# A change to a kernel

A Trainium2 kernel in Tile. Each change is traced through the code before it is run; then its result is given, and at the end why.

## The inputs

From the reference program:

~~~python
kernel_name = 'mk_sandwich_d1_jaxref_r4_e9ebc0'
_drawn_inputs = setup_inputs
def setup_inputs(seed: int=0):
    np.random.seed(seed)
    _w = jnp.asarray
    def _L0_attn_setup():
        import jax, jax.numpy as jnp
        import numpy as np
        B, S, HIDDEN = (2, 512, 1024)
        TP = 2
        PART = HIDDEN // TP
        NUM_HEADS = 16 // TP
        HEAD_DIM = PART // NUM_HEADS
        MASKED_BIAS = -10000.0
        key = jax.random.key(seed)
        k_x, k_wq, k_bq, k_wo, k_bo = jax.random.split(key, 5)
        x = jax.random.normal(k_x, (B, S, HIDDEN), dtype=jnp.float32)
        w_qkv = jax.random.normal(k_wq, (3 * PART, HIDDEN), dtype=jnp.float32) * 0.02
        b_qkv = jax.random.normal(k_bq, (3 * PART,), dtype=jnp.float32) * 0.02
        w_o = jax.random.normal(k_wo, (HIDDEN, PART), dtype=jnp.float32) * 0.02
        b_o = jax.random.normal(k_bo, (HIDDEN,), dtype=jnp.float32) * 0.02
        return {'x': x, 'w_qkv': w_qkv, 'b_qkv': b_qkv, 'w_o': w_o, 'b_o': b_o}
    _L0_attn_in = _L0_attn_setup()
    def _L0_ffn_setup():
        import jax, jax.numpy as jnp
        import numpy as np
        RANKS = (8, 16, 32, 64)
        TOPK = 1
        SCALING = 1.0 / 4
        key = jax.random.key(seed)
        ks = jax.random.split(key, 7)
        D_IN, D_OUT, MAX_R, N_RANKS = (1024, 1024, 64, len(RANKS))
        B_, S_ = (4, 512)
        return {'hidden_states': jax.random.normal(ks[0], (B_, S_, D_IN), jnp.float32), 'W': jax.random.normal(ks[1], (D_OUT, D_IN), jnp.float32) * 0.02, 'b': jax.random.normal(ks[2], (D_OUT,), jnp.float32) * 0.02, 'A': jax.random.normal(ks[3], (MAX_R, D_IN), jnp.float32) * 0.02, 'B': jnp.zeros((D_OUT, MAX_R), jnp.float32) + jax.random.normal(ks[4], (D_OUT, MAX_R), jnp.float32) * 0.02, 'gate_w': jax.random.normal(ks[5], (N_RANKS, D_IN), jnp.float32) * 0.02, 'gate_b': jax.random.normal(ks[6], (N_RANKS,), jnp.float32) * 0.02}
    _L0_ffn_in = _L0_ffn_setup()
    _d = {'L0_attn_x': _L0_attn_in['x'], 'L0_attn_w_qkv': _L0_attn_in['w_qkv'], 'L0_attn_b_qkv': _L0_attn_in['b_qkv'], 'L0_attn_w_o': _L0_attn_in['w_o'], 'L0_attn_b_o': _L0_attn_in['b_o'], 'L0_ffn_W': _L0_ffn_in['W'], 'L0_ffn_b': _L0_ffn_in['b'], 'L0_ffn_A': _L0_ffn_in['A'], 'L0_ffn_B': _L0_ffn_in['B'], 'L0_ffn_gate_w': _L0_ffn_in['gate_w'], 'L0_ffn_gate_b': _L0_ffn_in['gate_b']}
    _x0 = _d['L0_attn_x']
    _d['L0_attn_x'] = jax.random.normal(jax.random.fold_in(jax.random.key(seed), 1), (8, 512, 1024), dtype=_x0.dtype)
    del _x0
    return _d
def setup_inputs(seed=0):
    import zlib
    import numpy as np
    out = dict(_drawn_inputs(seed))
    spreads = {}
    factors = {'L0_ffn_b': 3.238, 'L0_ffn_gate_b': 22.242}
    for name, (base, spread) in spreads.items():
        noise = np.random.default_rng([zlib.crc32(name.encode()), seed]).standard_normal(out[name].shape)
        drawn = base * np.exp(spread * noise) if base else spread * noise
        out[name] = jnp.asarray(drawn.astype(out[name].dtype))
    for name, factor in factors.items():
        out[name] = (out[name] * factor).astype(out[name].dtype)
    return out
~~~

## The kernel

This version passes the check below. Parts that the changes do not touch are left out, as marked.

~~~python
import heapq
from contextlib import ExitStack
import concourse.bass as bass
import concourse.tile as tile
from concourse import mybir, bass_isa
from concourse._compat import with_exitstack
F32 = mybir.dt.float32
F16 = mybir.dt.float16
BF16 = mybir.dt.bfloat16
I32 = mybir.dt.int32
AF = mybir.ActivationFunctionType
ALU = mybir.AluOpType
AX = mybir.AxisListType
PSUM = bass.MemoryType.PSUM
DRAM = bass.MemoryType.DRAM
EPS = 1e-5
# ... lines 17 to 21 left out
PASSES = ((0, 0), (0, 1), (1, 0))
class Order:
# ... lines 24 to 30 left out
    def after(self, d, fn):
        self.at(self.now + d, fn)
# ... lines 33 to 35 left out
    def skip(self):
        t, _, fn = heapq.heappop(self.heap)
        self.now = max(self.now, t)
        fn()
    def drain(self):
        while self.heap:
            self.skip()
    def until(self, ready):
        while not ready():
            self.skip()
    def run(self, gen):
        self.pump()
        for _ in gen:
            self.pump()
@with_exitstack
def kernel_body(
# ... lines 52 to 58 left out
    wf: bass.AP,
# ... lines 60 to 62 left out
    gb: bass.AP,
    jinv: bass.AP,
    rinv: bass.AP,
    out: bass.AP,
):
    nc = tc.nc
    P = 128
    NB, S, D = x.shape
    NT = S // P
    KC = D // P
    NP = 4
# ... lines 74 to 79 stand in the diff
    hp = ctx.enter_context(tc.tile_pool(name="half", bufs=1))
    sp = ctx.enter_context(tc.tile_pool(name="small", bufs=4))
    dp = ctx.enter_context(tc.tile_pool(name="dram", bufs=1, space=DRAM))
    pmm = ctx.enter_context(tc.tile_pool(name="pmm", bufs=3, space=PSUM))
    ps2 = ctx.enter_context(tc.tile_pool(name="ps2", bufs=2, space=PSUM))
    pav = ctx.enter_context(tc.tile_pool(name="pav", bufs=1, space=PSUM))
    V, A, G_, PE, SY = nc.vector, nc.scalar, nc.gpsimd, nc.tensor, nc.sync
    uid = [0]
    def T(pool, shape, dt, tag, bufs=None):
        uid[0] += 1
        kw = {} if bufs is None else {"bufs": bufs}
        return pool.tile(shape, dt, tag=tag, name=f"{tag}_{uid[0]}", **kw)
    cols = cp.tile([P, 192], F32, tag="cols", name="cols")
    ncol = [0]
    def C(shape, dt=F32, name=None):
        if len(shape) == 2 and shape[1] <= 12:
            ncol[0] += shape[1]
            assert ncol[0] <= 192
            return cols[:, ncol[0] - shape[1] : ncol[0]]
        return cp.tile(shape, dt, tag=name, name=name)
    def stage(shape, tag="f4"):
        return T(fp, shape, F32, tag, {"f4": 3, "a32": 2, "xr": 2}[tag])
    def small(w, tag):
        return T(sp, [P, w], F32, tag)
    first = len(nc.cur_bb.bb.instructions)
    def in_order(first):
        last = {}
        info = mybir.DependencyInfo(mybir.DependencyClass.NoSync, mybir.DependencyReason.DATA)
        for ins in nc.cur_bb.bb.instructions[first:]:
            if ins.engine in last:
                tc.add_manual_dep(ins, last[ins.engine], info, reason="order of the work")
            last[ins.engine] = ins.name
    o = Order()
    after = o.after
# ... lines 114 to 134 left out
    def absmax(dst, src):
        V.tensor_reduce(dst, src, AX.X, ALU.max, apply_absolute_value=True)
    def split(dst_hi, dst_lo, src, scale, eng=V):
        A.activation(dst_hi, src, AF.Copy, scale=scale)
        after(8, lambda: low_part(dst_lo, src, scale, dst_hi, eng))
    def low_part(lo, src, scale, hi, eng):
        if eng is G_:
            A.activation(src, src, AF.Copy, scale=scale)
            G_.tensor_tensor(lo, src, hi, ALU.subtract)
        else:
            V.scalar_tensor_tensor(lo, src, scale, hi, ALU.mult, ALU.subtract)
    def times(dst, src, s1, s2=None):
        if s2 is None:
            V.tensor_scalar(dst, src, s1, None, ALU.mult)
        else:
            V.tensor_scalar(dst, src, s1, s2, ALU.mult, ALU.mult)
    def fetch(src, d, fn, tag="f4", shape=(P, D)):
        st = stage(list(shape), tag)
        SY.dma_start(out=st, in_=src)
        after(d, lambda: fn(st))
    w = {}
    def new_weights():
        w["A"] = T(wp, [P, 2, KC, S], F16, "wA")
        w["B"] = T(wp, [P, 2, 4, KC, P], F16, "wB")
# ... lines 159 to 165 stand in the diff
    bv = C([P, NP])
    sc_qk = C([P, 8])
    sc_v = C([P, 1])
    m_v = C([P, 4])
    inv = {}
    def load_x(b, t, tag="f4"):
        xt = stage([P, D], tag)
        SY.dma_start(out=xt, in_=x[b, t * P : (t + 1) * P, :])
        return xt
    def load_chunk(c, tag="f4", eng=SY):
        st = stage([P, KC, P], tag)
        eng.dma_start(out=st, in_=wqkv[c])
        return st
    def chunk_max(dst, st, c):
        absmax(dst, st.rearrange("p a b -> p (a b)"))
        V.tensor_tensor(dst, dst, bq_abs[:, c : c + 1], ALU.max)
    def w_qk(c):
        pair, isk = c % 4, c // 4
        wt = w["B"] if pair < 2 else w["C"]
        n = (pair % 2) * 2 + isk
        return wt[:, 0, n], wt[:, 1, n], sc_qk[:, c : c + 1]
    def split_hi(c, st):
        hi, _, scale = w_qk(c)
        A.activation(hi, st, AF.Copy, scale=scale)
    def split_lo(c, st, eng=V):
        hi, lo, scale = w_qk(c)
        low_part(lo, st, scale, hi, eng)
    def split_qk(c, st, eng=V):
        split_hi(c, st)
        after(8, lambda: split_lo(c, st, eng))
    def split_v(j, st):
        js = slice(j * P, (j + 1) * P)
        split(w["A"][:, 0, :, js], w["A"][:, 1, :, js], st, sc_v, G_ if j == 1 else V)
    def scale_qk(pair, r):
# ... lines 200 to 203 left out
        ps = slice(pair, pair + 1)
        times(esc[:, ps], p[:, 0:1], p[:, 1:2], 1.0 / 64)
        times(nesc[:, ps], esc[:, ps], -1.0)
    def prep_qk(pair, sts=None, d=24):
# ... lines 208 to 213 left out
        def scale(r):
# ... lines 215 to 222 left out
    def prep_v(sts):
        m = C([P, 1])
        V.tensor_reduce(m, m_v, AX.X, ALU.max)
        r = pow2_reduce(m)
        def scale():
            _, i = pow2(r)
            inv["v"] = i
            times(sc_v, i, 4.0)
            times(bv, bq_raw[:, 8:12], i, 8.0)
            for j in range(4):
                after(2 + 5 * j, lambda j=j: split_v(j, sts[j]))
        after(3, scale)
# ... lines 235 to 240 stand in the diff
            m = C([P, 1])
            V.tensor_reduce(m, m4, AX.X, ALU.max)
            after(6, lambda: scale(pow2_reduce(m)))
        def scale(r):
            def go():
                _, i = pow2(r)
                times(sc_o, i, 2.0 ** 13)
                sa = C([P, 1])
                times(sa, sc_o, inv["v"], 8.0)
                times(eps_a, sa, sa, EPS)
                after(20, lambda: times(bo_s, bo_s, sa))
            after(6, go)
        for j in range(4):
# ... lines 254 to 265 stand in the diff
            G_.tensor_scalar(v, var, eps, None, ALU.add)
        else:
            G_.tensor_tensor(v, var, eps, ALU.add)
        y = small(n, "lny")
        G_.tensor_tensor(y, v, mhalf[:, :n], ALU.pow)
        t = small(n, "lnt")
        G_.tensor_tensor(t, y, y, ALU.mult)
        G_.tensor_tensor(t, t, v, ALU.mult)
        G_.tensor_scalar(t, t, -0.5 * mul, 1.5 * mul, ALU.mult, ALU.add)
        rstd = small(n, "rstd")
        G_.tensor_tensor(rstd, y, t, ALU.mult)
        return rstd
    def bn_half(st6, k, src):
        V.bn_stats(st6[:, k, :], src)
    def bn_mv(st6, mv=None):
        if mv is None:
            mv = small(2, "mv")
        V.bn_aggr(mv, st6)
        return mv
    def new_st6():
        return T(sp, [P, 2, 6], F32, "st6")
    def ln_stats(xt, mv=None):
        st6 = new_st6()
        for k in range(2):
            bn_half(st6, k, xt[:, k * S : (k + 1) * S])
        return bn_mv(st6, mv)
    def normalise(xt, mv, rstd):
        V.tensor_scalar(xt, xt, mv[:, 0:1], rstd, ALU.subtract, ALU.mult)
    def new_hl(xt):
        hl = T(hp, [P, 2, D], F16, "hl", 2)
        A.copy(hl[:, 0, :], xt)
        return hl
    def ln_low(eng, hl, xt):
        eng.tensor_tensor(hl[:, 1, :], xt, hl[:, 0, :], ALU.subtract)
# ... lines 300 to 302 left out
    def ln_chain(xt, XT, t, mul, done):
        def s1():
            mv = ln_stats(xt)
            after(6, lambda: s2(mv))
        def s2(mv):
            rstd = rstd_of(mv[:, 1:2], EPS, mul)
            after(14, lambda: s3(mv, rstd))
        def s3(mv, rstd):
            normalise(xt, mv, rstd)
            after(6, s4)
        def s4():
            hl = new_hl(xt)
            after(8, lambda: s5(hl))
        def s5(hl):
            ln_low(G_, hl, xt)
            after(14, lambda: (ln_T(hl, XT(), t), done()))
        after(24, s1)
    def new_XT():
        return T(hp, [P, 2, KC, S], F16, "XT", 2)
    x1 = [[T(dp, [P, D], F32, f"x1_{b}_{t}") for t in range(NT)] for b in range(NB)]
    nb_all = C([P, NB, NP, NT, 2], F32, "nb_all")
    def mm(ps, lhsT, rhs, start, stop, cost=None):
        PE.matmul(ps, lhsT=lhsT, rhs=rhs, start=start, stop=stop)
        o.now += ps.free_size() / 512 if cost is None else cost
    def mm3(ps, lhs, rhs, n):
        for j, (a, b) in enumerate(PASSES):
            for k in range(n):
                mm(ps, lhs(a, k), rhs(b, k), k == 0 and j == 0, k == n - 1 and j == 2)
                yield
    def v_block(st, t):
        XT = st["XT"]
        ps = T(pmm, [P, S], F32, "mm")
# ... lines 335 to 343 left out
    HALF = (slice(0, 64), slice(64, 128))
    def qk_chunk(st, c):
        pair, isk = c % 4, c // 4
        XT = st["XT"]
        wt = w["B"] if pair < 2 else w["C"]
        n = (pair % 2) * 2 + isk
        ps = T(pmm, [P, S], F32, "mm")
        for ts in (slice(0, S),) if st["n_ln"] else [slice(t * P, (t + 1) * P) for t in range(NT)]:
# ... lines 352 to 354 left out
        bc = bq[:, c : c + 1]
# ... lines 356 to 374 left out
    def softmax_block(st, pair, i):
# ... lines 376 to 379 left out
        ts = slice(i * P, (i + 1) * P)
# ... lines 381 to 387 left out
        def s1():
            rmax = small(2, "rmax")
            for h in range(2):
                e = T(fp, [P, S], F32, "e", 4)
                if full:
                    keep, drop, fill = full
                    c0 = S - P - i * P
                    V.tensor_tensor(e, s[:, h, :], keep[:, c0 : c0 + S], ALU.mult)
                    V.scalar_tensor_tensor(
                        e, drop[:, c0 : c0 + S], fill[:, pair : pair + 1], e, ALU.mult, ALU.add
                    )
                    V.tensor_reduce(rmax[:, h : h + 1], e, AX.X, ALU.max)
                else:
                    V.tensor_tensor_reduce(
                        out=e[:, :L], in0=s[:, h, :L], in1=mask[:, S - L :], scale=1.0,
                        scalar=-3e38, op0=ALU.add, op1=ALU.max, accum_out=rmax[:, h : h + 1],
                    )
                pe.append(e)
            times(nb, rmax, nesc[:, pair : pair + 1])
            after(7, s2)
        def s2():
            for h in range(2):
                A.activation(
                    pe[h][:, :L], pe[h][:, :L], AF.Exp, bias=nb[:, h : h + 1],
                    scale=esc[:, pair : pair + 1], accum_out=rsum[:, h : h + 1],
                )
            after(10, s3)
        def s3():
            V.reciprocal(rr, rsum)
            times(rr, rr, 1024.0)
            after(3, s4)
        def s4():
            hl = T(hp, [P, NT, 2, 2, P], F16, "phl", 2)
            e3 = [e[:, :L].rearrange("p (j f) -> p j f", f=P) for e in pe]
            for h in range(2):
                A.activation(hl[:, :n, h, 0, :], e3[h], AF.Copy, scale=rr[:, h : h + 1])
            after(7, lambda: s5(hl, e3))
        def s5(hl, e3):
            for h in range(2):
                V.scalar_tensor_tensor(
                    hl[:, :n, h, 1, :], e3[h], rr[:, h : h + 1], hl[:, :n, h, 0, :],
                    ALU.mult, ALU.subtract,
                )
            after(6, lambda: s6(hl))
        def s6(hl):
            PT = T(hp, [P, NT, 2, 2, P], F16, "PT", 4)
            SY.dma_start_transpose(
                out=PT[:, :n].rearrange("p j h s t -> p (j h s) t"),
                in_=hl[:, :n].rearrange("p j h s f -> p (j h s f)"),
            )
            st["PT"][pair, i] = PT
# ... lines 439 to 449 left out
    def av_block(st, pair, i, n):
        if i == 0:
            st["av"] = T(pav, [P, S], F32, "av")
        av, PT = st["av"], st["PT"].pop((pair, i))
# ... lines 454 to 464 left out
        def s1():
            v32 = T(fp, [P, S], F32, "v32", 1)
            A.activation(v32, av, AF.Identity, bias=bv[:, pair : pair + 1], scale=2.0 ** -10)
            after(5, lambda: s2(v32))
        def s2(v32):
            VT = T(hp, [P, 2, S], F16, "VT", 6)
            V.tensor_copy(VT[:, 0, :], v32)
            after(4, lambda: s3(v32, VT))
        def s3(v32, VT):
            G_.tensor_tensor(VT[:, 1, :], v32, VT[:, 0, :], ALU.subtract)
            after(6, lambda: st["VT"].__setitem__(pair, VT))
        after(2, s1)
    def o_block(st, b, t):
        ts = slice(t * P, (t + 1) * P)
        st6 = new_st6()
        a = []
        def evac(ps, h):
            if h == 0:
                a.append(stage([P, D], "a32"))
            a32 = a[0]
            hs = slice(h * S, (h + 1) * S)
            V.tensor_tensor(a32[:, hs], ps, bo_s[:, hs], ALU.add)
            bn_half(st6, h, a32[:, hs])
            if h == 1:
                mv = bn_mv(st6)
                after(6, lambda: s2(mv))
        def s2(mv):
            rstd = rstd_of(mv[:, 1:2], eps_a, 1.0)
            after(14, lambda: s3(mv, rstd))
        def s3(mv, rstd):
            normalise(a[0], mv, rstd)
            after(6, s4)
        def s4():
            a32 = a[0]
            G_.tensor_tensor(a32, a32, xr, ALU.add)
            after(24, lambda: SY.dma_start(out=x1[b][t], in_=a32))
        for h in range(2):
            ps = T(pmm, [P, S], F32, "mm")
            yield from mm3(
                ps, lambda a, p: st["VT"][p][:, a, ts],
                lambda b_, p: w["O"][:, b_, p, h * S : (h + 1) * S], NP,
            )
            if h == 0:
                xr = load_x(b, t, "xr")
# ... lines 509 to 516 stand in the diff
        f["rinv"] = C([P, G])
        SY.dma_start(out=f["rinv"], in_=rinv.partition_broadcast(P))
    def scales_f():
        m8, mx = C([P, 8]), C([P, 5])
        def max_ag(st):
            for k, sl in enumerate((slice(0, R), slice(R, R + G))):
                V.tensor_reduce(
                    mx[:, 1 + k : 2 + k], st[:, :, sl], AX.XY, ALU.max, apply_absolute_value=True
# ... lines 525 to 531 stand in the diff
        after(600, lambda: fetch(bf.partition_broadcast(P), 36, lambda st: absmax(mx[:, 4:5], st)))
        after(650, lambda: V.tensor_reduce(mx[:, 0:1], m8, AX.X, ALU.max))
        def reduce():
            r = pow2_reduce(mx)
            after(8, lambda: scale(r))
# ... lines 537 to 549 stand in the diff
            times(f["gi"], p[:, 2:3], 2.0 ** -15)
            times(f["b"], p[:, 1:2], sw, 2.0)
# ... lines 552 to 558 stand in the diff
        B1 = C([P, D], F16, "B1")
        B2 = C([P, D], F16, "B2")
        f.update(AG=AG, B1=B1, B2=B2)
        def do_ag(st):
            split(AG[:, 0, :, :R], AG[:, 1, :, :R], st[:, :, :R], f["a"])
            split(AG[:, 0, :, R:], AG[:, 1, :, R:], st[:, :, R:], f["g"])
        def do_b(st):
            A.activation(B1, st, AF.Copy, scale=f["b"])
            G_.memset(B2, 0.0)
            after(8, lambda: V.scalar_tensor_tensor(
                B2[:R], st[:R], f["b"][:R], B1[:R], ALU.mult, ALU.subtract
            ))
        def do_bias(st):
            bh = T(hp, [P, D], F16, "hl", 2)
            A.activation(B2[64:65, :], st[64:65, :], AF.Copy, scale=f["bias"][64:65])
            A.activation(bh[96:97, :], st[96:97, :], AF.Copy, scale=f["bias"][96:97])
            after(10, lambda: V.scalar_tensor_tensor(
                B2[96:97, :], st[96:97, :], f["bias"][96:97], bh[96:97, :],
                ALU.mult, ALU.subtract,
            ))
        def load_bias():
            st = stage([P, D])
            SY.dma_start(out=st[64:65, :], in_=bf)
            SY.dma_start(out=st[96:97, :], in_=bf)
            after(24, lambda: do_bias(st))
# ... lines 584 to 703 stand in the diff
            XT=new_XT(), v={}, qk={}, PT={}, VT={}, todo=[], s_time=s_time, full=full, n_ln=0,
            nb=nb_all[:, b],
        )
    def count(st):
# ... lines 708 to 718 stand in the diff
    cq = [load_chunk(0, "a32"), load_chunk(4, "a32")]
    xs += [load_x(0, 2), load_x(0, 3, "xr")]
    vst = T(wp, [P, 4, KC, P], F32, "wC")
    for j, c in enumerate((1, 5)):
        SY.dma_start(out=vst[:, j], in_=wqkv[c])
    XT = sa[0]["XT"]
    rs = [None] * NT
    def stats(t):
        mv = T(sp, [P, 2, 2], F32, "mv2")
        for j in range(2):
            ln_stats(xs[t + j], mv[:, j, :])
        r = rstd_of(mv[:, :, 1], EPS, 2.0, 2)
        rs[t : t + 2] = [(mv[:, j, :], r[:, j : j + 1]) for j in range(2)]
    def norm(t):
        normalise(xs[t], *rs[t])
# ... lines 734 to 742 left out
    hl = [new_hl(xs[t]) for t in range(2)]
# ... lines 744 to 752 left out
    hl = [new_hl(xs[2])]
    A.dma_start(out=vst[:, 2], in_=wqkv[8])
# ... lines 755 to 762 left out
    SY.dma_start(out=vst[:, 3], in_=wqkv[9])
    vw = [vst[:, 2], vst[:, 3], load_chunk(10, "xr"), load_chunk(11)]
# ... lines 765 to 767 left out
    after(38, lambda: prep_v(vw))
    for n, d in ((2, 90), (3, 156)):
        after(d, lambda n=n: prep_qk(n))
    for b in range(NB):
        st = sa[b]
        o.until(lambda: b == 0 or st["n_ln"] == NT)
        if b + 1 < NB:
            def start(b=b):
                sa[b + 1] = new_a(b + 1)
            after(20, start)
# ... lines 778 to 798 stand in the diff
        def vv(*ts):
            for t in ts:
                o.run(v_block(st, t))
        def oo(*ts):
            for t in ts:
                if b > 0:
                    pv = sa[b - 1]
                    o.until(lambda: len(pv["VT"]) == NP)
                    o.run(o_block(pv, b - 1, t))
        qk(0, 4)
        if b == 0:
            qk(1, 5)
            vv(0, 1)
        else:
            vv(0, 1)
# ... lines 814 to 832 stand in the diff
        lows = pow2_reduce(low)
        flag = C([P, 1]).bitcast(I32)
        V.tensor_scalar(flag, lows, LOW, None, ALU.is_ge)
# ... lines 836 to 860 stand in the diff
        first = len(nc.cur_bb.bb.instructions)
        fill = C([P, NP])
        V.tensor_scalar(fill.bitcast(I32), esc.bitcast(I32), -1, 254 << 23, ALU.mult, ALU.add)
        times(fill, fill, MASKED)
        new_weights()
        new_wC()
        for c in range(8):
            split_qk(c, load_chunk(c))
            o.drain()
# ... lines 870 to 875 stand in the diff
                ln1(st, b, t)
                o.drain()
            for t in range(NT):
                o.run(v_block(st, t))
                o.drain()
            keep, drop = stage([P, D], "xr"), stage([P, D], "xr")
            G_.memset(keep, 1.0)
            G_.affine_select(
                out=keep, in_=keep, pattern=[[-1, D]],
                compare_op=ALU.is_ge, fill=0.0, base=S - P, channel_multiplier=1,
            )
            V.tensor_scalar(drop, keep, -1.0, 1.0, ALU.mult, ALU.add)
            st["full"] = (keep, drop, fill)
            for p in range(NP):
                o.run(qk_chunk(st, p))
                o.run(qk_chunk(st, 4 + p))
                o.drain()
# ... lines 893 to 911 stand in the diff
    L0_ffn_A, L0_ffn_B, L0_ffn_gate_w, L0_ffn_gate_b,
):
    import numpy as _np
    import concourse.bacc as _bacc
    import concourse.tile as _tile
    from concourse import mybir as _mybir
    from concourse.bass_utils import run_bass_kernel_spmd as _run
    c = _np.ascontiguousarray
    x = c(L0_attn_x)
    nb, s, d = x.shape
    f32 = x.dtype
    lay = {
        "x": x,
        "wqkv": c(L0_attn_w_qkv.reshape(12, 128, 8, 128).transpose(0, 3, 2, 1)),
# ... lines 926 to 934 stand in the diff
        ),
        "bl": c(_np.concatenate([L0_ffn_B.transpose(1, 0)] * 2, 0)),
        "gb": c(L0_ffn_gate_b.reshape(1, 4)),
        "jinv": (1.0 / (_np.arange(64) + 0.5)).astype(f32).reshape(1, 64),
        "rinv": (1.0 / _np.array([8, 16, 32, 64])).astype(f32).reshape(1, 4),
    }
    nc = _bacc.Bacc("TRN2", target_bir_lowering=False, num_devices=1, dynamic_dma_scratch_size=1024)
    arrays, args = {}, []
    for name, a in lay.items():
        arrays[f"in_{name}_dram"] = a
        args.append(
            nc.dram_tensor(
                f"in_{name}_dram", a.shape, _mybir.dt.from_np(a.dtype), kind="ExternalInput"
# ... lines 948 to 956 left out
~~~

## The check

Each version is built for the chip and then run in the instruction-level simulator with its race detector on. The run must end, and the outputs must be finite and agree with the reference within bounds. A version can fail by a data race, a semaphore race, a deadlock, NaN or inf, wrong values, a read of memory that it has not written, or a refusal by the build. The simulator fills memory that was never written with NaN and refuses most reads of bytes that still belong to an earlier tile. Tile gives a tile its slot at its first write; tiles of one tag take their slots in the order in which the code first writes them, while other ready work may be reordered; a deadlock over slots is found when the kernel is built.

## Change 1, to the kernel above

~~~diff
--- before.py
+++ after.py
@@ -74,6 +74,7 @@
     R = 64
     G = 4
     S_STEP, AV_LAG, K_LAG = 22, 72, 18
+    F0 = max(1, min(2, NB - 6))
     cp = ctx.enter_context(tc.tile_pool(name="const", bufs=1))
     wp = ctx.enter_context(tc.tile_pool(name="wts", bufs=1))
     fp = ctx.enter_context(tc.tile_pool(name="f4", bufs=1))
@@ -159,7 +160,9 @@
     def new_wC():
         w["C"] = T(wp, [P, 2, 4, KC, P], F16, "wC")
     new_weights()
-    w["O"] = T(wp, [P, 2, NP, D], F16, "wO")
+    def new_wO():
+        w["O"] = T(wp, [P, 2, NP, D], F16, "wO")
+    new_wO()
     bq = C([P, 8])
     esc = C([P, NP])
     nesc = C([P, NP])
@@ -235,6 +238,13 @@
     bo_s = C([P, D], F32, "bo_s")
     eps_a = C([P, 1])
     sc_o = C([P, 1])
+    def split_o(d, step):
+        for j in range(4):
+            after(d + step * j, lambda j=j: fetch(
+                wo[j], 36, lambda st: split(
+                    w["O"][:, 0, j, :], w["O"][:, 1, j, :], st, sc_o, G_ if j % 2 else V
+                )
+            ))
     def prep_o():
         m4 = C([P, 4])
         def reduce():
@@ -254,12 +264,7 @@
             after(30 * j, lambda j=j: fetch(wo[j], 36, lambda st: absmax(m4[:, j : j + 1], st)))
         after(136, reduce)
         SY.dma_start(out=bo_s, in_=bo.partition_broadcast(P))
-        for j in range(4):
-            after(150 + 30 * j, lambda j=j: fetch(
-                wo[j], 36, lambda st: split(
-                    w["O"][:, 0, j, :], w["O"][:, 1, j, :], st, sc_o, G_ if j % 2 else V
-                )
-            ))
+        split_o(150, 30)
     def rstd_of(var, eps, mul, n=1):
         v = small(n, "lnv")
         if isinstance(eps, float):
@@ -509,8 +514,8 @@
             after(2, lambda ps=ps, h=h: evac(ps, h))
     f = {}
     def load_f_consts():
-        f["gb"] = C([P, NT, G], F32, "gb_f")
-        for t in range(NT):
+        f["gb"] = C([P, 2, G], F32, "gb_f")
+        for t in range(2):
             SY.dma_start(out=f["gb"][:, t, :], in_=gb.partition_broadcast(P))
         f["jinv"] = C([P, R], F32, "jinv_f")
         SY.dma_start(out=f["jinv"], in_=jinv.partition_broadcast(P))
@@ -525,7 +530,7 @@
                 )
         for j in range(8):
             after(60 * j, lambda j=j: fetch(
-                wf[j // 4, j % 4], 36, lambda st: absmax(m8[:, j : j + 1], st)
+                wf[j], 36, lambda st: absmax(m8[:, j : j + 1], st)
             ))
         after(480, lambda: fetch(ag, 36, max_ag, shape=(P, KC, R + G)))
         after(540, lambda: fetch(bl, 36, lambda st: absmax(mx[:, 3:4], st)))
@@ -537,13 +542,14 @@
         def scale(r):
             p, i = pow2(r)
             sw, u = C([P, 1]), C([P, 1])
-            times(sw, i[:, 0:1], 2.0 ** 14)
+            times(sw, i[:, 0:1], 2.0 ** 12)
             times(u, i[:, 1:2], i[:, 3:4], 2.0 ** 13)
             V.tensor_tensor(sw, sw, u, ALU.min)
             times(u, i[:, 4:5], 2.0 ** 23)
             V.tensor_tensor(sw, sw, u, ALU.min)
-            for name in ("a", "g", "gi", "b", "bias", "eps"):
+            for name in ("a", "g", "gi", "b", "bias"):
                 f[name] = C([P, 1])
+            f["eps"] = C([P, 2])
             f["w"] = sw
             times(f["a"], i[:, 1:2], 2.0 ** 10)
             times(f["g"], i[:, 2:3], 2.0 ** 10)
@@ -552,7 +558,8 @@
             times(f["bias"], sw, 2.0 ** -9)
             sf = C([P, 1])
             times(sf, sw, 32.0)
-            times(f["eps"], sf, sf, EPS)
+            for t in range(2):
+                times(f["eps"][:, t : t + 1], sf, sf, EPS)
         after(670, reduce)
     def prep_fx():
         AG = C([P, 2, KC, R + G], F16, "AG")
@@ -584,120 +591,254 @@
         fetch(ag, 36, do_ag, shape=(P, KC, R + G))
         after(40, lambda: fetch(bl, 36, do_b))
         after(80, load_bias)
-    def prep_w(h):
-        wt = T(wp, [P, 2, KC, S], F16, "wA" if h == 0 else "wB")
-        f["W", h] = wt
-        def do(j, st):
-            js = slice(2 * j, 2 * j + 2)
-            split(wt[:, 0, js, :], wt[:, 1, js, :], st, f["w"], G_ if j % 2 else V)
-        for j in range(4):
-            after(32 * j, lambda j=j: fetch(
-                wf[h, j].rearrange("p (a o) -> p a o", a=2), 24, lambda st: do(j, st),
-                shape=(P, 2, S),
-            ))
+    A11, A12, A21, A22, S1, S2, S3, S4 = range(8)
+    B11, B12, B21, B22, T1, T2, T3, T4 = range(8)
+    HC = KC // 2
+    Q = S // 2
+    wd = [T(dp, [P, 2, HC, S], F16, f"wd_{k}") for k in range(8)]
+    def write_w(j, h):
+        st, t = stage([P, 4, Q]), stage([P, 4, Q])
+        hs = slice(h * Q, (h + 1) * Q)
+        for i in range(2):
+            SY.dma_start(
+                out=st[:, 2 * i : 2 * i + 2],
+                in_=wf[i * HC + j].rearrange("p (a c) -> p a c", a=2)[:, :, hs],
+            )
+        def sums():
+            for n, x, y, op in (
+                (0, st[:, 1], st[:, 0], ALU.subtract), (1, t[:, 0], st[:, 3], ALU.subtract),
+                (2, st[:, 3], st[:, 1], ALU.subtract), (3, st[:, 2], t[:, 1], ALU.add),
+            ):
+                V.tensor_tensor(t[:, n], x, y, op)
+            after(4, lambda: parts(st, 0, lambda: after(6, lambda: parts(t, 4, lambda: None))))
+        def parts(src, k0, then):
+            hl = T(hp, [P, 2, 4, Q], F16, "hl", 2)
+            split(hl[:, 0], hl[:, 1], src, f["w"])
+            def write():
+                for k in range(4):
+                    if k0 + k != B12:
+                        SY.dma_start(out=wd[k0 + k][:, :, j, hs], in_=hl[:, :, k])
+                then()
+            after(18, write)
+        after(36, sums)
+    f["W"] = {}
+    def load_w(tag, *ks):
+        wt = T(wp, [P, 2, 2, HC, S], F16, tag)
+        for n, k in enumerate(ks):
+            SY.dma_start(out=wt[:, n], in_=wd[k])
+            f["W"][k] = wt[:, n]
+    sx = {}
+    pairs = [(b, 2 * i) for b in range(NB) for i in range(2)]
+    def new_pair(q):
+        sx[q] = dict(XT=T(hp, [P, 2, 4 * KC, P], F16, "XT", 2))
+    def x_prep(q):
+        b, t = pairs[q]
+        N0, N1, S12 = (
+            T(hp, [P, D], F32, "PT", 4) if q % 2 and q > 1 else stage([P, D]) for _ in range(3)
+        )
+        N = (N0, N1)
+        lo, hi = slice(0, S), slice(S, D)
+        for i in range(2):
+            SY.dma_start(out=N[i], in_=x1[b][t + i])
+        def transpose(hl, n):
+            for s in range(2):
+                SY.dma_start_transpose(
+                    out=sx[q]["XT"][:, s, n * KC : (n + 1) * KC, :], in_=hl[:, s, :]
+                )
+        def s1():
+            mv = T(sp, [P, 2, 2], F32, "mv2")
+            for i in range(2):
+                ln_stats(N[i], mv[:, i, :])
+            after(6, lambda: s2(mv))
+        def s2(mv):
+            r = rstd_of(mv[:, :, 1], EPS, 32.0, 2)
+            after(14, lambda: s3(mv, r))
+        def s3(mv, r):
+            for i in range(2):
+                normalise(N[i], mv[:, i, :], r[:, i : i + 1])
+            after(5, s4)
+        def s4():
+            hl = [new_hl(N[i]) for i in range(2)]
+            V.tensor_tensor(S12[:, lo], N[1][:, lo], N[1][:, hi], ALU.add)
+            V.tensor_tensor(S12[:, hi], N[0][:, lo], S12[:, lo], ALU.subtract)
+            after(8, lambda: s5(hl))
+        def s5(hl):
+            ln_low(G_, hl[0], N[0])
+            ln_low(V, hl[1], N[1])
+            after(12, lambda: s6(hl))
+        def s6(hl):
+            if q not in sx:
+                after(2, lambda: s6(hl))
+                return
+            for i in (1, 0):
+                transpose(hl[i], i)
+            V.tensor_tensor(N[0][:, lo], N[0][:, lo], N[1][:, lo], ALU.subtract)
+            V.tensor_tensor(N[0][:, hi], N[0][:, hi], S12[:, hi], ALU.add)
+            h2 = new_hl(S12)
+            after(6, lambda: s7(h2))
+        def s7(h2):
+            h3 = new_hl(N[0])
+            ln_low(G_, h2, S12)
+            after(12, lambda: s8(h2, h3))
+        def s8(h2, h3):
+            transpose(h2, 2)
+            ln_low(G_, h3, N[0])
+            after(14, lambda: (transpose(h3, 3), sx[q].__setitem__("ready", True)))
+        after(30, s1)
     def route(st):
         XT = st["XT"]
-        ps = T(pmm, [P, NT, R + G], F32, "mm")
-        for t in range(NT):
-            for _ in mm3(
-                ps[:, t, :], lambda a, k: XT[:, a, k, t * P : (t + 1) * P],
-                lambda b, k: f["AG"][:, b, k, :], KC,
-            ):
-                pass
+        ps = T(pmm, [P, 2, R + G], F32, "mm")
+        for t in range(2):
+            yield from mm3(
+                ps[:, t, :], lambda a, k: XT[:, a, t * KC + k, :], lambda b, k: f["AG"][:, b, k, :],
+                KC,
+            )
         def s1():
-            xa = T(fp, [P, NT, R], F32, "v32", 1)
-            g = T(sp, [P, NT, G], F32, "g")
+            xa = T(fp, [P, 2, R], F32, "v32", 1)
+            g = T(sp, [P, 2, G], F32, "g")
             V.scalar_tensor_tensor(g, ps[:, :, R:], f["gi"], f["gb"], ALU.mult, ALU.add)
-            mx = small(NT, "gmx")
+            mx = small(2, "gmx")
             V.tensor_reduce(mx, g, AX.X, ALU.max)
-            V.tensor_tensor(g, g, mx.unsqueeze(2).to_broadcast([P, NT, G]), ALU.is_ge)
-            V.tensor_tensor(g, g, f["rinv"].unsqueeze(1).to_broadcast([P, NT, G]), ALU.mult)
-            iv = small(NT, "giv")
+            V.tensor_tensor(g, g, mx.unsqueeze(2).to_broadcast([P, 2, G]), ALU.is_ge)
+            V.tensor_tensor(g, g, f["rinv"].unsqueeze(1).to_broadcast([P, 2, G]), ALU.mult)
+            iv = small(2, "giv")
             V.tensor_reduce(iv, g, AX.X, ALU.max)
             V.tensor_tensor(
-                xa, f["jinv"].unsqueeze(1).to_broadcast([P, NT, R]),
-                iv.unsqueeze(2).to_broadcast([P, NT, R]), ALU.is_gt,
+                xa, f["jinv"].unsqueeze(1).to_broadcast([P, 2, R]),
+                iv.unsqueeze(2).to_broadcast([P, 2, R]), ALU.is_gt,
             )
             V.scalar_tensor_tensor(xa, ps[:, :, :R], 2.0 ** -11, xa, ALU.mult, ALU.mult)
-            xh = T(hp, [P, 2, NT, P], F16, "phl", 2)
+            xh = T(hp, [P, 2, 2, P], F16, "phl", 2)
             G_.memset(xh[:, 1, :, R:], 0.0)
             G_.memset(xh[:, 1, :, 64:65], ONE)
             G_.memset(xh[:, 1, :, 96:97], ONE)
-            after(7, lambda: s2(xa, xh))
+            after(6, lambda: s2(xa, xh))
         def s2(xa, xh):
             for s in range(2):
                 A.copy(xh[:, s, :, :R], xa)
-            after(5, lambda: s3(xa, xh))
+            after(4, lambda: s3(xa, xh))
         def s3(xa, xh):
             V.tensor_tensor(xh[:, 0, :, R:], xa, xh[:, 0, :, :R], ALU.subtract)
-            after(3, lambda: s4(xh))
+            after(2, lambda: s4(xh))
         def s4(xh):
-            XA = T(hp, [P, 2, NT, P], F16, "k", 3)
+            XA = T(hp, [P, 2, 2, P], F16, "k", 3)
             SY.dma_start_transpose(
                 out=XA.rearrange("p s t c -> p (s t) c"), in_=xh.rearrange("p s t c -> p (s t c)")
             )
             st["XA"] = XA
-        after(3, s1)
-    def f_block(st, b, t):
+        after(2, s1)
+    def f_pair(q, others=(None, None)):
+        b, t = pairs[q]
+        st = sx[q]
         XT = st["XT"]
-        ts = slice(t * P, (t + 1) * P)
-        last = b == NB - 1 and t == NT - 1
-        if last:
-            y = [T(pmm, [P, S], F32, "mm") for _ in range(2)]
+        last = q == len(pairs) - 1
+        yield from route(st)
+        st6 = [new_st6() for _ in range(2)]
+        y = {}
+        def prod(ps, xi, wi, start, stop=True):
+            w_ = f["W"][wi]
+            for j, (pa, pb) in enumerate(PASSES):
+                for k in range(HC):
+                    mm(
+                        ps, XT[:, pa, xi * HC + k, :], w_[:, pb, k, :],
+                        start and j == 0 and k == 0, stop and j == 2 and k == HC - 1,
+                    )
+                    yield
+        def lora(ps, i, h, start=False):
+            o.until(lambda: "XA" in st)
+            for s, bm in enumerate((f["B1"], f["B2"])):
+                mm(ps, st["XA"][:, s, i, :], bm[:, h * S : (h + 1) * S], start and s == 0, s == 1)
+                yield
+        def bank():
+            return T(pmm, [P, S], F32, "mm")
+        def tile_(tag):
+            return T(hp, [P, S], F32, tag, {"v": 6, "q": 3}[tag])
+        def add(dst, x, z):
+            V.tensor_tensor(dst, x, z, ALU.add)
+        def finish(*rows):
+            n = len(rows)
+            mv = T(sp, [P, n, 2], F32, f"mvf{n}")
+            for j, i in enumerate(rows):
+                bn_mv(st6[i], mv[:, j, :])
+            after(5, lambda: f1(rows, mv))
+        def f1(rows, mv):
+            n = len(rows)
+            xr = []
+            for j, i in enumerate(rows):
+                xr.append(stage([P, D], "xr"))
+                SY.dma_start(out=xr[j], in_=x1[b][t + i])
+            rstd = rstd_of(mv[:, :, 1], f["eps"][:, :n], 1.0, n)
+            after(10, lambda: f2(rows, mv, xr, rstd))
+        def f2(rows, mv, xr, rstd):
+            nmr = small(len(rows), "nmr")
+            V.scalar_tensor_tensor(nmr, mv[:, :, 0], -1.0, rstd, ALU.mult, ALU.mult)
+            after(2, lambda: f3(rows, xr, nmr, rstd))
+        def f3(rows, xr, nmr, rstd):
+            for j, i in enumerate(rows):
+                for h in range(2):
+                    r = y[i, h]
+                    A.activation(
+                        r, r, AF.Identity, bias=nmr[:, j : j + 1], scale=rstd[:, j : j + 1]
+                    )
+                    after(4 + 6 * (2 * j + h), lambda i=i, h=h, r=r, x=xr[j]: f4_(i, h, r, x))
+        def f4_(i, h, r, xr):
+            hs = slice(h * S, (h + 1) * S)
+            eng = V if last and h == 0 else G_
+            eng.tensor_tensor(r, r, xr[:, hs], ALU.add)
+            rows = slice((t + i) * P, (t + i + 1) * P)
+            after(10, lambda: SY.dma_start(out=out[b, rows, hs], in_=r))
+        def u1(ps):
+            y[0, 0] = tile_("v")
+            A.copy(y[0, 0], ps)
+        def u2(ps):
+            y[1, 0] = tile_("v")
+            add(y[1, 0], ps, y[0, 0])
+        def u4(ps):
+            y[0, 1] = tile_("q")
+            add(y[0, 1], ps, y[1, 0])
+        def u3(ps):
+            y[1, 1] = tile_("q")
+            add(y[1, 1], ps, y[0, 1])
+            add(y[1, 0], ps, y[1, 0])
+        def sum_(i, h, ps):
+            add(y[i, h], ps, y[i, h])
+            bn_half(st6[i], h, y[i, h])
+        for xi, wi, then in ((A11, B11, u1), (S2, T2, u2), (S1, T1, u4)):
+            ps = bank()
+            yield from prod(ps, xi, wi, True)
+            after(1, lambda then=then, ps=ps: then(ps))
+        p7, l22 = (T(ps2, [P, 2, S], F32, "s")[:, 0, :] for _ in range(2))
+        yield from prod(p7, S3, T3, True)
+        after(1, lambda: u3(p7))
+        if others[0]:
+            yield from others[0]()
+        c11 = bank()
+        yield from prod(c11, A12, B21, True, False)
+        yield from lora(c11, 0, 0)
+        after(1, lambda: sum_(0, 0, c11))
+        yield from lora(l22, 1, 1, True)
+        after(1, lambda: sum_(1, 1, l22))
+        c12 = bank()
+        yield from prod(c12, S4, B22, True, False)
+        yield from lora(c12, 0, 1)
+        def row0():
+            sum_(0, 1, c12)
+            if last:
+                finish(0)
+        after(1, row0)
+        if others[1]:
+            yield from others[1]()
+        c21 = bank()
+        if T4 in f["W"]:
+            yield from prod(c21, A22, T4, True, False)
         else:
-            yy = T(ps2, [P, 2, S], F32, "s")
-            y = [yy[:, h, :] for h in range(2)]
-        st6 = new_st6()
-        def products(hs):
-            for k in range(KC):
-                for j, (pa, pb) in enumerate(PASSES):
-                    for h in hs:
-                        first = k == 0 and j == 0
-                        mm(y[h], XT[:, pa, k, ts], f["W", h][:, pb, k, :], first, False)
-                        yield
-            o.until(lambda: "XA" in st)
-            XA = st["XA"]
-            for s, bm in enumerate((f["B1"], f["B2"])):
-                for h in hs:
-                    mm(y[h], XA[:, s, t, :], bm[:, h * S : (h + 1) * S], False, s == 1)
-                    yield
-        if last:
-            yield from products((0,))
-            after(2, lambda: bn_half(st6, 0, y[0]))
-            yield from products((1,))
-        else:
-            yield from products((0, 1))
-        xr = stage([P, D], "xr")
-        SY.dma_start(out=xr, in_=x1[b][t])
-        def s1():
-            for h in (1,) if last else (0, 1):
-                bn_half(st6, h, y[h])
-            mv = bn_mv(st6)
-            after(8, lambda: s2(mv))
-        def s2(mv):
-            rstd = rstd_of(mv[:, 1:2], f["eps"], 1.0)
-            after(10, lambda: s3(mv, rstd))
-        def s3(mv, rstd):
-            nmr = small(1, "nmr")
-            times(nmr, mv[:, 0:1], rstd, -1.0)
-            after(2, lambda: s4(nmr, rstd))
-        def s4(nmr, rstd):
-            r = stage([P, D], "a32")
-            for h in range(2):
-                rh = r[:, h * S : (h + 1) * S]
-                if last and h == 0:
-                    V.tensor_scalar(rh, y[h], rstd, nmr, ALU.mult, ALU.add)
-                else:
-                    A.activation(rh, y[h], AF.Identity, bias=nmr, scale=rstd)
-            after(9, lambda: s5(r))
-        def s5(r):
-            for eng, hs in ((V, slice(0, S)), (G_, slice(S, D))) if last else ((G_, slice(0, D)),):
-                eng.tensor_tensor(r[:, hs], r[:, hs], xr[:, hs], ALU.add)
-                if last:
-                    SY.dma_start(out=out[b, ts, hs], in_=r[:, hs])
-            if not last:
-                after(24, lambda: SY.dma_start(out=out[b, ts, :], in_=r))
-        after(2, s1)
+            yield from prod(c21, A22, B21, True, False)
+            yield from prod(c21, A22, T2, False, False)
+        yield from lora(c21, 1, 0)
+        def row1():
+            sum_(1, 0, c21)
+            finish(*((1,) if last else (0, 1)))
+        after(1, row1)
     s_time = [-100.0]
     def new_a(b, full=None):
         return dict(
@@ -708,11 +849,7 @@
         st["n_ln"] = st.get("n_ln", 0) + 1
     def ln1(st, b, t):
         ln_chain(load_x(b, t), lambda: st["XT"], t, 2.0, lambda: count(st))
-    def ln2(b, t):
-        xt = stage([P, D])
-        SY.dma_start(out=xt, in_=x1[b][t])
-        ln_chain(xt, lambda: sf[b]["XT"], t, 32.0, lambda: count(sf[b]))
-    sa, sf = {}, {}
+    sa = {}
     sa[0] = new_a(0)
     SY.dma_start(out=bq_raw, in_=bqkv)
     xs = [load_x(0, t) for t in range(2)]
@@ -778,21 +915,19 @@
             for t in range(NT):
                 after((21 + 100 * t) if b else (60 + 66 * t), lambda b=b, t=t: ln1(sa[b + 1], b + 1, t))
         else:
-            def start_f():
-                sf[0] = dict(XT=new_XT())
-            after(20, start_f)
-            for t in range(NT):
-                after(21 + 100 * t, lambda t=t: ln2(0, t))
+            after(20, lambda: new_pair(0))
+            after(40, lambda: x_prep(0))
         if b == 0:
             after(330, prep_o)
-        if b == min(1, NB - 1):
+        if b == 1:
             after(255, load_f_consts)
-        if b == min(2, NB - 1):
+        if b == F0:
             after(60, scales_f)
-            if NB == 1:
-                after(450, prep_fx)
-        if b == 4:
-            after(60, prep_fx)
+        if b == F0 + 1:
+            after(300, prep_fx)
+        if b == F0 + 2:
+            for n in range(2 * HC):
+                after(60 + 150 * n, lambda n=n: write_w(n // 2, n % 2))
         def qk(*ps):
             for p in ps:
                 o.run(qk_chunk(st, p))
@@ -814,19 +949,18 @@
             qk(1, 5)
         vv(2, 3)
         if b == NB - 1:
-            after(4, lambda: prep_w(0))
-            after(132, lambda: prep_w(1))
+            load_w("wA", T2, B11)
+            load_w("wB", T1, B21)
         qk(2, 6)
         oo(0, 1)
+        if b == NB - 1:
+            x_prep(1)
         qk(3, 7)
+        if b == NB - 1:
+            load_w("wC", T3, B22)
+            new_pair(1)
         oo(2, 3)
-    o.until(lambda: sf[0].get("n_ln") == NT)
     pv = sa[NB - 1]
-    blocks = [(b, t) for b in range(NB) for t in range(NT)]
-    def ahead(m, d):
-        if m < len(blocks):
-            b, t = blocks[m]
-            after(d, lambda: ln2(b, t))
     def rows_low():
         low = C([P, 1])
         V.tensor_reduce(low, nb_all.rearrange("p b c i h -> p (b c i h)"), AX.X, ALU.max)
@@ -836,25 +970,21 @@
         after(40, lambda: f.__setitem__(
             "again", nc.values_load(flag[0:1, 0:1], min_val=0, max_val=1)
         ))
-    for n, (b, t) in enumerate(blocks):
-        if n == len(blocks) - 6:
-            rows_low()
-        if n == 0:
-            ahead(NT, 0)
-            o.until(lambda: "AG" in f)
-            route(sf[0])
-        if 3 <= n < 3 + NT:
-            o.until(lambda: len(pv["VT"]) == NP)
-            o.run(o_block(pv, NB - 1, n - 3))
-        if t == 0 and b + 1 < NB:
-            def start_f(b=b):
-                sf[b + 1] = dict(XT=new_XT())
-            after(1, start_f)
-        ahead(n + 5, 14)
-        o.run(f_block(sf[b], b, t))
-        if t == NT - 1 and b + 1 < NB:
-            o.until(lambda: sf[b + 1].get("n_ln") == NT)
-            route(sf[b + 1])
+    def last_o(*ts):
+        o.until(lambda: len(pv["VT"]) == NP)
+        for t in ts:
+            yield from o_block(pv, NB - 1, t)
+    for q in range(len(pairs)):
+        o.until(lambda: "ready" in sx[q])
+        if q > 0 and q + 1 < len(pairs):
+            new_pair(q + 1)
+        if q == 2:
+            load_w("wO", T4)
+        if q == len(pairs) - 3:
+            after(20, rows_low)
+        if q + 2 < len(pairs):
+            after(69, lambda: x_prep(q + 2))
+        o.run(f_pair(q, (lambda: last_o(0, 1), lambda: last_o(2, 3)) if q == 1 else (None, None)))
     o.drain()
     in_order(first)
     with tc.If(f["again"] > 0):
@@ -870,6 +1000,9 @@
         for j in range(4):
             split_v(j, load_chunk(8 + j))
             o.drain()
+        new_wO()
+        split_o(0, 50)
+        o.drain()
         for b in range(NB):
             st = new_a(b)
             for t in range(NT):
@@ -893,19 +1026,16 @@
             for t in range(NT):
                 o.run(o_block(st, b, t))
                 o.drain()
-        prep_w(0)
-        prep_w(1)
-        o.drain()
-        for b in range(NB):
-            st = sf[b] = dict(XT=new_XT())
-            for t in range(NT):
-                ln2(b, t)
-                o.drain()
-            route(st)
+        load_w("wA", T2, B11)
+        load_w("wB", T1, B21)
+        load_w("wC", T3, B22)
+        load_w("wO", T4)
+        for q in range(len(pairs)):
+            new_pair(q)
+            x_prep(q)
             o.drain()
-            for t in range(NT):
-                o.run(f_block(st, b, t))
-                o.drain()
+            o.run(f_pair(q))
+            o.drain()
         in_order(first)
 def kernel(
     L0_attn_x, L0_attn_w_qkv, L0_attn_b_qkv, L0_attn_w_o, L0_attn_b_o, L0_ffn_W, L0_ffn_b,
@@ -926,9 +1056,7 @@
         "bqkv": c(L0_attn_b_qkv.reshape(12, 128).transpose(1, 0)),
         "wo": c(L0_attn_w_o.transpose(1, 0).reshape(4, 128, d)),
         "bo": c(L0_attn_b_o.reshape(1, d)),
-        "wf": c(
-            L0_ffn_W.reshape(2, 512, 4, 2, 128).transpose(0, 2, 4, 3, 1).reshape(2, 4, 128, d)
-        ),
+        "wf": c(L0_ffn_W.transpose(1, 0).reshape(8, 128, d)),
         "bf": c(L0_ffn_b.reshape(1, d)),
         "ag": c(
             _np.concatenate([L0_ffn_A, L0_ffn_gate_w], 0).reshape(68, 8, 128).transpose(2, 1, 0)
~~~

### Trace

1. The hunks, in order.
- `F0 = max(1, min(2, NB - 6))` is 2 for NB = 8.
- `new_wO`, `split_o`: tag "wO" can be allocated again; the old loads move unchanged.
- `f["gb"]` becomes `[P, 2, G]`; `wf[j]` replaces `wf[j // 4, j % 4]`; `sw` uses 2^12; `f["eps"]` has two columns.
- `write_w`: DRAM tiles `wd[0..7]`, tags "f4" and "hl". `load_w`: tags "wA", "wB", "wC", "wO".
- `new_pair`, `x_prep`: tags "XT", "PT", "f4", "hl", "mv2", reads of `x1`.
- `route` handles two row tiles; `f_pair` forms seven products over "mm" and "s", with tags "v", "q", "xr".
- Schedule: `prep_fx` at b = 3, `write_w` from b = 4, `load_w` and the first two `x_prep` at b = 7, a loop of 16 pairs.
- The If block repeats the `load_w` calls and the loop of 16 pairs, with drains; the host lays `wf` out as (8, 128, 1024).

2. Shapes. HC = 4, Q = 256. A `load_w` tile is 2·2·4·512·2 = 16384 bytes per partition, equal to "wA" (2·8·512·2), "wB", "wC" (2·4·8·128·2) and "wO" (2·4·1024·2). XT is 2·32·128·2 = 16384 as before. An F32 `[P, D]` under "PT" is 4096 bytes, equal to 4·2·2·128·2. `hl` in `parts` is 2·4·256·2 = 4096. `C` takes one more column; the total cannot be formed. No large tag grows.

3. Does `write_w` fill what is read? `wf[c][p, o] = W[o, 128c + p]`. `st[:, 0..3]` holds B11, B12 (chunk j, output halves) and B21, B22 (chunk 4 + j). `t0 = B12 - B11`, `t1 = t0 - B22`, `t2 = B22 - B12`, `t3 = B21 + t1`. n = 0..7 covers j = 0..3 and both `hs`. `wd[B12]` is never written, and the `load_w` calls name T2, B11, T1, B21, T3, B22, T4 only, so it is never read.

4. Operands. XT index `xi * HC + k`: 0..7 is N0 (A11, A12), 8..15 is N1 (A21, A22), 16..23 is S12, 24..31 the rewritten N0. `S1 = A21 + A22`, `S2 = A11 - S1`, `S3 = A11 - A21`, `S4 = A12 + S2`. `h2` and `h3` take the two "hl" slots after `transpose(hl[i], i)`, traced just before in `s6`; `ln_low(G_, hl[0], N[0])` in `s5` precedes the overwrite of N0.

5. Algebra. U1 = A11·B11. y[1,0] = U2 = U1 + S2·T2; both factors are the negated Winograd terms, so the signs cancel. y[0,1] = U2 + S1·T1.
- C11 = U1 + A12·B21.
- C12 = U2 + S1·T1 + S4·B22. Terms in B11: A11 - S2 - S1 = 0. In B12: S2 + S1 = A11. In B22: -S2 + A12 + S2 = A12.
- C22 = U2 + S1·T1 + S3·T3. B11: 0. B12: A11 - S3 = A21. B22: -S2 + S3 = A22.
- C21 = U2 + S3·T3 + A22·(B21 + T2). B11: A11 - S2 - A22 = A21. B12: S2 - S3 + A22 = 0. B22: -S2 + S3 - A22 = 0. B21: A22.
All four blocks are exact. The LoRA calls `(c11,0,0)`, `(l22,1,1)`, `(c12,0,1)`, `(c21,1,0)` match row and half.

6. Trace order of the in-place sums. `u2` must be traced after `u1`, `u3` after `u4`, and `u3` before `sum_(0, 1, c12)` rewrites y[0,1]. Each is queued with `after(1, ...)` at increasing `o.now`, a 12-matmul product apart, and the heap pops by time. `u3` precedes `sum_(1, 0, c21)` likewise.

7. Range. `pow2` is left out. The printed scale drops from 2^14 to 2^12 while T4 sums four blocks, so the fp16 bound on weights is unchanged. S4 sums four normalised values times 32: about 32·4·5 = 640, far under 65504. `f["b"]`, `f["bias"]` and `sf` are all derived from `sw`, so the LoRA, bias and eps terms follow. The low parts stay well above fp16's subnormal step relative to the weights.

8. PSUM groups. The Trainium skill, page "PSUM — Partial Sum Buffer", states that a first matmul clears the bits of its whole bank but not the data. In `route`, t = 1 starts in the same bank after t = 0 has finished its 24 matmuls, on columns 68..135; t = 0's data remain. Each `prod` starts once per tile; `c21` without T4 continues with `start` False. `p7` and `l22` are two "s" tiles, two slots, bank 0 of each. `l22` starts with `lora(..., True)`.

9. "mm" slots (3). Pair order: route, U1, U2, U4, c11, c12, c21. U4 needs the route tile's slot, released by `s1`, queued 2 units after a route costing 48·68/512 ≈ 6.4. For q = 1 the `o_block` tiles come between, each evacuated 2 units later. No tile is held past two successors.

10. "v" (6) and "q" (3). Each pair takes two of each. y[0,1] of pair q+1 takes the third "q" slot; y[1,1] needs the slot of y[0,1] of pair q. That store is queued 1 + 5 + 10 + 2 + 10 + 10 = 38 units after pair q ends. `u3` of pair q+1 comes at about 6 + 48 + 1 = 55. The release is traced first. For q = 0 the attention's "v" and "q" tiles share these tags; their allocation lines are left out.

11. Are the `x1` reads behind their writes? `x_prep(0)` reads `x1[0][0..1]`, written at b = 1. Batch 7 is written in pair 1 and read by `x_prep(14)`, queued at q = 12. `lambda: x_prep(q + 2)` binds late, but fires at 69 inside pair q, which lasts at least 6.4 + 84 + 8 = 98 units, so q is unchanged.

12. XT slots (2). `new_pair(0)` follows `sa[7]`; `new_pair(1)` is first written after `qk(3, 7)`, the last reader of batch 7's XT, because `s6` retries until `q in sx`. For pair q+2, `s6` is due 69 + 30 + 6 + 14 + 5 + 8 + 12 = 144 after pair q starts, past the end of an ordinary pair. In pair 1, which is longer by four `o_block`s, `s6` of q = 3 retries until `new_pair(3)` at q = 2. That retry runs from the heap during `until`/`pump`; `sx[2]["ready"]` does not depend on it, although `x_prep(3)` holds both "hl" slots, since `x_prep(2)` began at 69 in pair 0 and took its tiles about 100 units earlier.

13. Weight tags. `load_w("wA")` follows `vv(2, 3)`, `"wB"` follows `qk(1, 5)`, `"wC"` follows `qk(3, 7)`, `"wO"` comes at q = 2 after `last_o(2, 3)`. Pairs 0 and 1 take the two-product branch. `w["O"]` is rebuilt inside the If before `o_block`. The last `write_w` starts at 60 + 150·7 = 1110 after b = 4 begins; three batches lie between, each with 8·24 + 4·24 + 4·24 = 384 units before attention products, and part of b = 7 besides. With the left-out `av_block` costs the margin is met; the printed lines alone give 3·384 + 144 > 1110 + 82.

14. Staging. `x_prep` for even q takes all three "f4" slots; q = 0 (at 40) releases them by about 140, and `x_prep(1)` is called after `vv`, `qk(2, 6)` and `oo(0, 1)`, over 200 units in. Odd q > 1 use "PT"; pair 1's `last_o(0, 1)` waits for all VT at about unit 54, before `x_prep(3)` at 69. `write_w` shares "f4" and "hl" with `ln1`, whose period is 100 against 150; each holder releases without needing a later slot of the same tag.

15. Legality. GpSimd touches SBUF only (`r`, `xr`, `hl`). Each VectorE `add` has one PSUM input. All transposes are issued from SY with F16 data.

16. Weighing. No certain fault was found. The riskiest parts are slot cycles on "hl", "f4" and "q" under `in_order`, and the read of `wd` in `load_w`, closed by the count in step 13. The riskiest single access is y[1,1]'s "q" slot, closed by `after(10, ... out=out[b, rows, hs], in_=r)` being traced at 38 against 55. The version is expected to pass, with a build-time deadlock as the likeliest alternative.

Verdict before the run: it passes the check (chance of passing: 66 in 100).

### Result

The version passed the check.

## Why change 1 passed

A near version deadlocked:

~~~text
DeadlockException: Deadlock detected!
Tile hl_2105_12113 (needed by I-12114, InstTensorCopy from kernel.py::297) is waiting for a slot of tag 'hl' of pool 'half' (bufs=2); all of that tag's slots are held by hl_2077_11936, hl_2078_11938.
Tile wO_2101_12080 (needed by I-12081, InstDMACopy from kernel.py::624) is waiting for a slot of tag 'wO' of pool 'wts' (bufs=1); all of that tag's slots are held by wO_3_90.
If the tiles on a line above must be live at the same time, raise bufs= for their tag or give some of them another tag.
  line 1077, in kernel: with _tile.TileContext(nc) as tc:
~~~

From that version to this one (the hunks that bear on the fault; 4 others are left out):

~~~diff
--- before.py
+++ after.py
@@ -161,5 +161,7 @@
         w["C"] = T(wp, [P, 2, 4, KC, P], F16, "wC")
     new_weights()
-    w["O"] = T(wp, [P, 2, NP, D], F16, "wO")
+    def new_wO():
+        w["O"] = T(wp, [P, 2, NP, D], F16, "wO")
+    new_wO()
     bq = C([P, 8])
     esc = C([P, NP])
@@ -237,4 +239,11 @@
     eps_a = C([P, 1])
     sc_o = C([P, 1])
+    def split_o(d, step):
+        for j in range(4):
+            after(d + step * j, lambda j=j: fetch(
+                wo[j], 36, lambda st: split(
+                    w["O"][:, 0, j, :], w["O"][:, 1, j, :], st, sc_o, G_ if j % 2 else V
+                )
+            ))
     def prep_o():
         m4 = C([P, 4])
@@ -256,10 +265,5 @@
         after(136, reduce)
         SY.dma_start(out=bo_s, in_=bo.partition_broadcast(P))
-        for j in range(4):
-            after(150 + 30 * j, lambda j=j: fetch(
-                wo[j], 36, lambda st: split(
-                    w["O"][:, 0, j, :], w["O"][:, 1, j, :], st, sc_o, G_ if j % 2 else V
-                )
-            ))
+        split_o(150, 30)
     def rstd_of(var, eps, mul, n=1):
         v = small(n, "lnv")
@@ -1000,4 +1001,7 @@
             split_v(j, load_chunk(8 + j))
             o.drain()
+        new_wO()
+        split_o(0, 50)
+        o.drain()
         for b in range(NB):
             st = new_a(b)
~~~

The change makes a second tile under tag "wO" with `load_w("wO", T4)` at `q == 2`, and pool "wts" has `bufs=1`. The rule comes from the code and the message: a tile keeps its slot until its last reader, so every read of the first `w["O"]` must precede that load. The kernel before the change had only one "wO" tile, so nothing ever waited for the slot.

In the main path the last reader is `last_o(2, 3)` in pair 1. The If block runs `o_block` again. The lines `new_wO()` and `split_o(0, 50)` there point `w["O"]` at a fresh tile and refill it, so the first tile has no reader after pair 1.

The near version lacks those lines. Its If block still reads the first tile, so `wO_3_90` keeps the slot while `wO_2101_12080`, the tile that the DMA in `load_w` fills, waits for it in the code before the If.

The "hl" line is likely a consequence. `in_order` chains SY, so the `s6` transposes that free `hl_2077_11936` and `hl_2078_11938` stand behind the stuck load, and `new_hl` gets no slot for `hl_2105_12113`.

Tile found this cycle while building, so no program resulted. The near version with only these lines added was not run.

On a chip. No chip run of this version is shown, and a pass in the simulator leaves that open.

The trace in hindsight. Step 13 decided it: "`w["O"]` is rebuilt inside the If before `o_block`". Step 16 named the "q" slot as riskiest instead.

Step 13, "3·384 + 144": `qk(0, 4)`, `vv(0, 1)`, `qk(1, 5)` and `vv(2, 3)` precede `load_w`, which is 192 at 24 units each, so 1344 against 1192. "The printed lines alone give" is false, since the matmul loops of `qk_chunk` and `v_block` are left out.

Step 14, "without needing a later slot of the same tag": `st` is still held when `sums` writes `t`, a second "f4" slot; with one `ln1` tile, three fit.

Steps 7 and 10 rested on left-out lines. The pass settles the slot-cycle doubts on "hl", "f4" and "q".

To carry over. When a change allocates a new tile under a `bufs=1` tag, list every later reader of the old tile, including code repeated inside a `tc.If` block, and check that each is pointed at a fresh, refilled tile.
